# A change to a kernel

A Trainium2 kernel in raw Bass. Each change is traced through the code before it is run; then its result is given, and at the end why.

## The inputs

From the reference program:

~~~python
kernel_name = 'mk_macaron_d1_jaxref_r8_043eac'
_drawn_inputs = setup_inputs
def setup_inputs(seed: int=0):
    np.random.seed(seed)
    _w = jnp.asarray
    def _L0_attn_setup():
        import jax, jax.numpy as jnp
        import numpy as np
        from jax import lax
        N_EMBD = 128
        N_HEAD = 16
        HEAD_DIM = N_EMBD // N_HEAD
        EPS = 1e-06
        B, T = (4, 256)
        def _feature_map(x):
            return jax.nn.elu(x) + 1.0
        key = jax.random.key(seed)
        ks = jax.random.split(key, 5)
        scale = 1.0 / np.sqrt(N_EMBD)
        return {'x': jax.random.normal(ks[0], (B, T, N_EMBD), jnp.float32), 'W_attn': jax.random.normal(ks[1], (N_EMBD, 3 * N_EMBD), jnp.float32) * scale, 'b_attn': jax.random.normal(ks[2], (3 * N_EMBD,), jnp.float32) * 0.01, 'W_proj': jax.random.normal(ks[3], (N_EMBD, N_EMBD), jnp.float32) * scale, 'b_proj': jax.random.normal(ks[4], (N_EMBD,), jnp.float32) * 0.01}
    _L0_attn_in = _L0_attn_setup()
    def _L0_ffn_setup():
        import jax, jax.numpy as jnp
        import numpy as np
        B, S = (4, 64)
        H = 128
        I = 352
        E = 8
        K = 2
        IS = 176
        key = jax.random.key(seed)
        ks = jax.random.split(key, 8)
        def init(k, shape, fan_in):
            return (jax.random.normal(k, shape, jnp.float32) / np.sqrt(fan_in)).astype(jnp.float32)
        return {'hidden_states': jax.random.normal(ks[0], (B, S, H), jnp.float32), 'gate_w': init(ks[1], (H, E), H), 'Wg': init(ks[2], (E, H, I), H), 'Wu': init(ks[3], (E, H, I), H), 'Wd': init(ks[4], (E, I, H), I), 'Sg': init(ks[5], (H, IS), H), 'Su': init(ks[6], (H, IS), H), 'Sd': init(ks[7], (IS, H), IS)}
    _L0_ffn_in = _L0_ffn_setup()
    _d = {'L0_attn_x': _L0_attn_in['x'], 'L0_attn_W_attn': _L0_attn_in['W_attn'], 'L0_attn_b_attn': _L0_attn_in['b_attn'], 'L0_attn_W_proj': _L0_attn_in['W_proj'], 'L0_attn_b_proj': _L0_attn_in['b_proj'], 'L0_ffn_gate_w': _L0_ffn_in['gate_w'], 'L0_ffn_Wg': _L0_ffn_in['Wg'], 'L0_ffn_Wu': _L0_ffn_in['Wu'], 'L0_ffn_Wd': _L0_ffn_in['Wd'], 'L0_ffn_Sg': _L0_ffn_in['Sg'], 'L0_ffn_Su': _L0_ffn_in['Su'], 'L0_ffn_Sd': _L0_ffn_in['Sd']}
    _x0 = _d['L0_attn_x']
    _d['L0_attn_x'] = jax.random.normal(jax.random.fold_in(jax.random.key(seed), 1), (32, 256, 128), dtype=_x0.dtype)
    del _x0
    return _d
def setup_inputs(seed=0):
    import zlib
    import numpy as np
    out = dict(_drawn_inputs(seed))
    spreads = {}
    factors = {'L0_attn_b_attn': 3.526, 'L0_attn_b_proj': 3.795}
    for name, (base, spread) in spreads.items():
        noise = np.random.default_rng([zlib.crc32(name.encode()), seed]).standard_normal(out[name].shape)
        drawn = base * np.exp(spread * noise) if base else spread * noise
        out[name] = jnp.asarray(drawn.astype(out[name].dtype))
    for name, factor in factors.items():
        out[name] = (out[name] * factor).astype(out[name].dtype)
    return out
~~~

## The kernel

This version passes the check below. Parts that the changes do not touch are left out, as marked.

~~~python
from contextlib import ExitStack
import concourse.bass as bass
from concourse import mybir
F32, F16, I32, U32 = mybir.dt.float32, mybir.dt.float16, mybir.dt.int32, mybir.dt.uint32
ALU = mybir.AluOpType
ACT = mybir.ActivationFunctionType
AX = mybir.AxisListType
P = 128
D = 128
E = 8
K = 2
FI = 352
FS = 176
B, S = 32, 256
T = B * S
TILE = P
NJ = 4
GT = NJ * TILE
NG = T // GT
HEADS, HD = 16, 8
BLK = 256
HALVES = BLK // P
NBLK = T * K // BLK + E
NC = 3
FP = NC * P
SC = 2
UNITS = SC * 2
SW = FS // SC
REGION = T + BLK
ROWS = E * REGION + E * BLK
WORDS = 130
NOTOK = float(1 << 20)
SX, SWT, SH, SY, SBIAS = 10, 8, 2, 4, 10
EPS_LN, EPS_DEN = 1e-5, 1e-6
VD = HD + 1
KVW = HEADS * HD * VD
PHASES = 5
LAST = 4
def macaron(nc, x, w_attn, b_attn, w_proj, b_proj, gate_w, wg, wu, wd, sg, su, sd, out):
    ctx = ExitStack()
    with ctx:
        def sb(name, shape, dt=F32):
            return ctx.enter_context(nc.sbuf_tensor(name, shape, dt))
        def ps(name, shape, dt=F32):
            return ctx.enter_context(nc.psum_tensor(name, shape, dt))
        def sem(name):
            return ctx.enter_context(nc.semaphore(name))
        routed = nc.dram_tensor("routed_rows", (ROWS, WORDS), F32).ap()
        result = nc.dram_tensor("expert_results", (K * T, D), F32).ap()
        X = sb("X", [P, T // P * D])
        PR = sb("PR", [P, NG * NJ * K])
        WG = sb("WG", [P, 2, E * FP], F16)
        WU = sb("WU", [P, 2, E * FP], F16)
        WD = sb("WD", [P, 2, E * NC * D], F16)
        GW = sb("GW", [P, 2, E], F16)
        SGW = sb("SGW", [P, 2, FS], F16)
        SUW = sb("SUW", [P, 2, FS], F16)
        SDW = sb("SDW", [P, 2, SC * D], F16)
        AW = sb("AW", [P, 2, 3 * D], F16)
        PW = sb("PW", [P, 2, D], F16)
        WSIZE = E * NC * D
        space = sb("space", [P, 3 * WSIZE])
        expert_w = [space[:, w * WSIZE:(w + 1) * WSIZE] for w in range(3)]
        taken = [0]
        def reused(pattern, **sizes):
            n, at = 1, taken[0]
            for size in sizes.values():
                n *= size
            taken[0] += n
            return space[:, at:at + n].rearrange(pattern, **sizes)
        small_w = sb("small_w", [P, 2 * FS + SC * D + 4 * D + E])
        bias_f = sb("bias_f", [P, 4 * D])
        bias_l = sb("bias_l", [P, 4 * D], F16)
        bias = sb("bias", [P, 4 * D], F16)
        rows_a = sb("rows_a", [P, P], F16)
        rows_p = sb("rows_p", [P, P], F16)
        ident = sb("ident", [P, P], F16)
        before = sb("before", [P, P], F16)
        ones16 = sb("ones16", [P, P], F16)
        upto = sb("upto", [P, P])
        ones32 = sb("ones32", [P, P])
        expert_no = sb("expert_no", [P, NJ, E])
        block_no = sb("block_no", [P, NBLK])
        base = sb("base", [P, E])
        base_i = sb("base_i", [P, E], I32)
        region0 = sb("region0", [P, E])
        pad_rows = sb("pad_rows", [P, HALVES, WORDS])
        xn = sb("xn", [P, 2, NJ, D])
        stats = sb("stats", [P, 2, NJ, 6])
        mv = sb("mv", [P, 2, NJ, 2])
        var = sb("var", [P, 2, NJ])
        rstd = sb("rstd", [P, 2, NJ])
        shift = sb("shift", [P, 2, NJ])
        newton = sb("newton", [P, 2, NJ])
        row = [sb(f"row{u}", [P, NJ, WORDS]) for u in range(2)]
        xT = [sb(f"xT{u}", [P, 2, GT], F16) for u in range(2)]
        lg = sb("lg", [P, NJ, E])
        top = sb("top", [P, NJ, E])
        which = sb("which", [P, NJ, E], U32)
        margin = sb("margin", [P, NJ])
        pick = sb("pick", [P, K, NJ, E])
        chosen = sb("chosen", [P, NJ, E], F16)
        posb = sb("posb", [P, NJ, E])
        pk = sb("pk", [P, K, NJ, E])
        th = sb("th", [P, NJ])
        dstf = [sb(f"dstf{u}", [P, K, NJ]) for u in range(2)]
        dstc = sb("dstc", [P, K, NJ])
        idx = [sb(f"idx{u}", [P, K, NJ], U32) for u in range(2)]
        ssil = sb("ssil", [SW, SC, GT])
        sh32 = sb("sh32", [SW, SC, GT])
        shT = sb("shT", [SW, 2, SC, GT], F16)
        nb = sb("nb", [P, E])
        nbi = sb("nbi", [P, E], I32)
        cum = sb("cum", [P, E])
        past = sb("past", [P, NBLK, E])
        eb = sb("eb", [P, NBLK])
        startb = sb("startb", [P, NBLK])
        rowf = sb("rowf", [P, NBLK])
        row_i = sb("row_i", [P, NBLK], I32)
        exp_i = sb("exp_i", [P, NBLK], I32)
        xe = [sb(f"xe{u}", [P, HALVES, WORDS]) for u in range(2)]
        eT = [sb(f"eT{u}", [P, 2, BLK], F16) for u in range(2)]
        esil = [sb(f"esil{u}", [P, NC * BLK]) for u in range(2)]
        eh32 = [sb(f"eh32{u}", [P, NC * BLK]) for u in range(2)]
        ehT = [sb(f"ehT{u}", [P, 2, NC, BLK], F16) for u in range(2)]
        ey = [sb(f"ey{u}", [P, HALVES, D]) for u in range(2)]
        second = sb("second", [P, 2, HALVES])
        places = sb("places", [P, NBLK * HALVES])
        eidx = [sb(f"eidx{u}", [P, HALVES], U32) for u in range(2)]
        carrier = sb("carrier", [P, 2])
        Y = [reused("p (k j d) -> p k j d", k=K, j=NJ, d=D) for u in range(2)]
        YL = [space[:, u * K * GT:(u + 1) * K * GT].rearrange("p (k j d) -> p k j d", k=K, j=NJ) for u in range(LAST)]
        xa = sb("xa", [P, 2, NJ, D], F16)
        xaT = sb("xaT", [P, 2, GT], F16)
        relu = reused("p (q a d) -> p q a d", q=2, a=2, d=2 * D)
        expo = sb("expo", [P, 2, 2, 2 * D])
        qk = sb("qk", [P, 2, 2, 2 * D])
        val = sb("val", [P, 2, 2, HEADS, VD])
        kv = reused("p (q a w) -> p q a w", q=2, a=2, w=KVW)
        prod = sb("prod", [P, 2, KVW])
        num = reused("p (j h v) -> p j h v", j=NJ, h=HEADS, v=VD)
        rden = sb("rden", [P, NJ, HEADS])
        y32 = reused("p (j d) -> p j d", j=NJ, d=D)
        ya = sb("ya", [P, 2, NJ, D], F16)
        yaT = sb("yaT", [P, 2, GT], F16)
        is_row = sb("is_row", [P, 2])
        ffn = [0]
        PSUM = ps("PSUM", [P, 8 * 512])
        def bank(n, m=1):
            return PSUM[:, 512 * n:512 * (n + m)]
        PT = bank(0).bitcast(F16)
        PL = bank(1)
        PG = [bank(2), bank(3)]
        PO = bank(4)
        KV0 = (3 * 512 - KVW) // 2
        PKV = bank(5, 3)[:, KV0:KV0 + KVW]
        PE_T = bank(7).bitcast(F16)
        PE_Y = bank(6)
        s_small_weights, s_first_tokens, s_tokens = sem("s_small_weights"), sem("s_first_tokens"), sem("s_tokens")
        s_filled, s_constants, s_weights_low, s_weights_high = sem("s_filled"), sem("s_constants"), sem("s_weights_low"), sem("s_weights_high")
        s_expert_weights, s_bias_zeroed = [sem(f"s_expert_weights{w}") for w in range(3)], sem("s_bias_zeroed")
        s_phase = sem("s_phase")
        s_norm_high, s_norm_low, s_norm_turned, s_xT = sem("s_norm_high"), sem("s_norm_low"), sem("s_norm_turned"), sem("s_xT")
        s_logits, s_chosen, s_positions, s_placed_rows = sem("s_logits"), sem("s_chosen"), sem("s_positions"), sem("s_placed_rows")
        s_margin, s_tanh = sem("s_margin"), sem("s_tanh")
        s_shared_products, s_shared_silu, s_shared_hidden, s_shared_high, s_shared_low, s_shared_out, s_shared_added = (
            sem("s_shared_products"), sem("s_shared_silu"), sem("s_shared_hidden"), sem("s_shared_high"), sem("s_shared_low"), sem("s_shared_out"), sem("s_shared_added"))
        s_scattered = [sem("s_scattered0"), sem("s_scattered1")]
        s_row_ends, s_padded = sem("s_row_ends"), sem("s_padded")
        s_block_rows = [sem("s_block_rows0"), sem("s_block_rows1")]
        s_block_turned, s_block_T, s_block_products, s_block_silu, s_block_hidden, s_block_high, s_block_low, s_block_out, s_block_results, s_block_places = (
            sem("s_block_turned"), sem("s_block_T"), sem("s_block_products"), sem("s_block_silu"), sem("s_block_hidden"), sem("s_block_high"), sem("s_block_low"),
            sem("s_block_out"), sem("s_block_results"), sem("s_block_places"))
        s_carrier = sem("s_carrier")
        s_results = [sem("s_results0"), sem("s_results1")]
        s_Y = [sem("s_Y0"), sem("s_Y1")]
        s_YL = [sem(f"s_YL{u}") for u in range(LAST)]
        s_combined, s_weighed, s_deviations = sem("s_combined"), sem("s_weighed"), sem("s_deviations")
        s_attn_high, s_attn_low, s_attn_turned, s_xaT = sem("s_attn_high"), sem("s_attn_low"), sem("s_attn_turned"), sem("s_xaT")
        s_qkv_products, s_qkv_parts, s_features, s_outer, s_running_sums, s_sums_read = (
            sem("s_qkv_products"), sem("s_qkv_parts"), sem("s_features"), sem("s_outer"), sem("s_running_sums"), sem("s_sums_read"))
        s_y, s_y_high, s_y_low, s_y_turned, s_yaT, s_projected, s_attention_added = (
            sem("s_y"), sem("s_y_high"), sem("s_y_low"), sem("s_y_turned"), sem("s_yaT"), sem("s_projected"), sem("s_attention_added"))
        s_stored = sem("s_stored")
        def wait(eng, s, v):
            if not isinstance(v, int) or v > 0:
                eng.wait_ge(s, v)
        def phase_end(eng, n):
            eng.drain().then_inc(s_phase, 1)
            eng.wait_ge(s_phase, PHASES * n)
        def pairs(eng, first, last, step, tail=2):
            step(first, 0)
            step(first + 1, 1)
            with eng.Fori(0, (last - first - 2 - tail) // 2) as i:
                step(i * 2 + (first + 2), 0)
                step(i * 2 + (first + 3), 1)
            for n in range(last - tail, last):
                step(n, n % 2)
        def streams_of(eng, step):
            step(-2, 0, False, False, True, False)
            step(-1, 1, False, True, True, False)
            step(0, 0, True, True, True, False)
            with eng.Fori(0, (NG - 4) // 2) as i:
                step(i * 2 + 1, 1, True, True, True, True)
                step(i * 2 + 2, 0, True, True, True, True)
            step(NG - 3, 1, True, True, True, True)
            step(NG - 2, 0, True, True, False, True)
            step(NG - 1, 1, True, False, False, True)
            step(NG, 0, False, False, False, True)
        def slot(n, u):
            return u if ffn[0] == 0 else 0
        def cols(n, width, at=0, size=None):
            return bass.ds(n * width + at, width if size is None else size)
        def X3(n):
            return X[:, cols(n, GT)].rearrange("p (j d) -> p j d", j=NJ)
        block = ctx.enter_context(nc.Block())
        @block.sync
        def _(sp):
            def tokens(ap, g):
                return ap[g * GT:(g + 1) * GT, :].rearrange("(j p) d -> p j d", p=P)
            sp.dma_start(X3(0), tokens(x, 0)).then_inc(s_first_tokens, 16)
            sp.dma_start(X3(1), tokens(x, 1)).then_inc(s_first_tokens, 16)
            o = 0
            for w, n in ((gate_w, E), (sg, FS), (su, FS), (w_attn, 3 * D), (w_proj, D)):
                sp.dma_start(small_w[:, o:o + n], w).then_inc(s_small_weights, 16)
                o += n
            for c in range(SC):
                sp.dma_start(small_w[0:SW, o:o + D], sd[c * SW:(c + 1) * SW, :]).then_inc(s_small_weights, 16)
# ... lines 229 to 243 left out
            def pads(f):
                wait(sp, s_row_ends, f + 1)
                ends = nc.values_load_multi_w_load_instructions(base_i[0:1, :], engines=[sp.engine], min_val=0,
                                                                max_val=(E - 1) * REGION + T,
                                                                skip_runtime_bounds_check_because="counts of tokens")[1]
                for at in ends:
                    sp.dma_start(routed[bass.ds(at, BLK), :].rearrange("(h p) w -> p h w", p=P),
                                 pad_rows[:, :, :]).then_inc(s_padded, 16)
                sp.wait_ge(s_padded, 16 * (E * (f + 2)))
            def load_block(f):
                def step(n, u):
                    m = n - f * NBLK
                    wait(sp, s_block_T, n - 1)
                    wait(sp, s_block_places, n - 1)
                    at = sp.value_load(row_i[0:1, bass.ds(m, 1)], min_val=0, max_val=ROWS - BLK)
                    sp.dma_start(xe[u][:, :, :], routed[bass.ds(at, BLK), :].rearrange("(h p) w -> p h w", p=P)
                                 ).then_inc(s_block_rows[u], 16)
                return step
            def results(g, k):
                return result[bass.ds(g * GT + k * T, GT), :].rearrange("(j p) d -> p j d", p=P)
            def load_results(g, u):
                wait(sp, s_combined, g - 1)
                for k in range(K):
                    sp.dma_start(Y[u][:, k, :, :], results(g, k)).then_inc(s_Y[u], 16)
            def load_last(g, u):
                for k in range(K):
                    sp.dma_start(YL[u][:, k, :, :], results(g, k)).then_inc(s_YL[u], 16)
# ... lines 271 to 276 left out
                phase_end(sp, 2 * f + 1)
                pairs(sp, f * NBLK, (f + 1) * NBLK, load_block(f))
                phase_end(sp, 2 * f + 2)
                if f == 0:
                    pairs(sp, 0, NG, load_results)
            def store(g):
                sp.wait_ge(s_combined, g + (NG + 1))
                sp.dma_start(out[bass.ds(g * GT, GT), :].rearrange("(j p) d -> p j d", p=P), X3(g)).then_inc(s_stored, 16)
            for u in range(LAST):
                load_last(u, u)
            with sp.Fori(0, NG // LAST - 1) as i:
                for u in range(LAST):
                    store(i * LAST + u)
                    load_last(i * LAST + (LAST + u), u)
            for u in range(LAST):
                store(NG - LAST + u)
            sp.wait_ge(s_stored, 16 * NG)
        @block.gpsimd
        def _(pool):
            pool.memset(bias_f[:, :], 0.0)
            pool.drain().then_inc(s_bias_zeroed, 1)
            pool.memset(ones16[:, :], 1.0)
            pool.memset(rows_a[:, :], 0.0)
            pool.memset(rows_p[:, :], 0.0)
            pool.memset(ones32[:, :], 1.0)
            pool.memset(ident[:, :], 0.0)
            pool.memset(is_row[:, :], 0.0)
            pool.memset(pad_rows[:, :, :], 0.0)
            pool.drain()
            pool.memset(pad_rows[:, :, WORDS - 2:WORDS - 1], NOTOK)
            pool.memset(rows_a[0:2, :], 2.0 ** (SX + SWT - SBIAS))
            pool.memset(rows_p[0:2, :], 2.0 ** (SY + SWT - SBIAS))
            pool.drain().then_inc(s_filled, 1)
            pool.affine_select(out=ident[:, :], in_=ident[:, :], compare_op=ALU.not_equal, fill=1.0, base=0,
                               pattern=[[-1, P]], channel_multiplier=1)
            pool.affine_select(out=before[:, :], in_=ones16[:, :], compare_op=ALU.is_gt, fill=0.0, base=0,
                               pattern=[[1, P]], channel_multiplier=-1)
            pool.affine_select(out=upto[:, :], in_=ones32[:, :], compare_op=ALU.is_ge, fill=0.0, base=0,
                               pattern=[[1, P]], channel_multiplier=-1)
            pool.affine_select(out=is_row[:, :], in_=is_row[:, :], compare_op=ALU.not_equal, fill=1.0, base=0,
                               pattern=[[-1, 2]], channel_multiplier=1)
            pool.iota(expert_no[:, :, :], [[0, NJ], [1, E]], base=0, channel_multiplier=0,
                      allow_small_or_imprecise_dtypes=True)
            pool.iota(block_no[:, :], [[1, NBLK]], base=0, channel_multiplier=0,
                      allow_small_or_imprecise_dtypes=True)
            pool.iota(region0[:, :], [[REGION, E]], base=0, channel_multiplier=0,
                      allow_small_or_imprecise_dtypes=True)
            for u in range(2):
                pool.iota(row[u][:, :, WORDS - 2], [[TILE, NJ]], base=u * GT, channel_multiplier=1,
                          allow_small_or_imprecise_dtypes=True)
            pool.drain().then_inc(s_constants, 1)
            def scatter(n, u):
                pool.wait_ge(s_placed_rows, n + 1)
                pool.tensor_tensor(dstc[:, :, :], dstf[u][:, :, :],
                                   ones32[:, 0:K * NJ].rearrange("p (k j) -> p k j", k=K), ALU.mult)
                pool.drain()
                pool.tensor_copy(idx[u][:, :, :], dstc[:, :, :])
                pool.drain()
                for k in range(K):
                    for j in range(NJ):
                        pool.indirect_dma_start(routed, bass.IndirectOffsetOnAxis(ap=idx[u][:, k, j:j + 1], axis=0),
                                                row[u][:, j, :], None).then_inc(s_scattered[u], 16)
            def results(n, u):
                pool.wait_ge(s_block_results, n + 1)
                pool.tensor_tensor(carrier[:, u:u + 1], ones32[:, 0:1], ones32[:, 0:1], ALU.mult).then_inc(s_carrier, 1)
                for h in range(HALVES):
                    pool.indirect_dma_start(result, bass.IndirectOffsetOnAxis(ap=eidx[u][:, h:h + 1], axis=0),
                                            ey[u][:, h, :], None, bounds_check=K * T - 1, oob_is_err=False
                                            ).then_inc(s_results[u], 16)
            def low(n, dst, slot, high, s_high, s_low):
                pool.wait_ge(s_high, n + 1)
                pool.tensor_tensor(dst, xn[:, slot, :, :], high, ALU.subtract).then_inc(s_low, 1)
            def outer(m, q, a):
                pool.wait_ge(s_features, m * 2 + (q + 1))
                k4 = qk[:, q, a, D:2 * D].rearrange("p (h i j) -> p h i j", h=HEADS, j=1).to_broadcast([P, HEADS, HD, VD])
                v4 = val[:, q, a, :, :].rearrange("p h (i j) -> p h i j", i=1).to_broadcast([P, HEADS, HD, VD])
                pool.tensor_tensor(kv[:, q, a, :].rearrange("p (h i j) -> p h i j", h=HEADS, i=HD), k4, v4, ALU.mult
                                   ).then_inc(s_outer, 1)
            def combine(g, u):
                pool.wait_ge(s_weighed, g - 1)
                for k in range(K):
                    pool.tensor_tensor(X3(g), X3(g), Y[u][:, k, :, :], ALU.add)
                    last = pool.drain()
                last.then_inc(s_combined, 1)
            def row_low(n, u):
                low(n, row[u][:, :, D // 2:D].bitcast(F16), slot(n, u), row[u][:, :, 0:D // 2].bitcast(F16), s_norm_high, s_norm_low)
            for f in range(2):
                ffn[0] = f
                if f == 0:
                    pairs(pool, 0, NG, scatter)
                else:
                    def step(m, u, route, attend, ready, settle):
                        if attend:
                            outer(m + 1, 1, 0)
                        if ready and not (isinstance(m, int) and m in (-2, NG - 3)):
                            combine(m + 3, 1 - u)
                        if route:
                            row_low(m + NG, u)
                        if attend:
                            outer(m + 1, 1, 1)
                        if ready:
                            low(m + 2, xa[:, 1, :, :], 1, xa[:, 0, :, :], s_attn_high, s_attn_low)
                        if settle:
                            scatter(m + (NG - 1), 1 - u)
                        if ready:
                            outer(m + 2, 0, 0)
                            outer(m + 2, 0, 1)
                    for q in range(2):
                        pool.memset(val[:, q, :, :, HD:VD], 1.0)
                    streams_of(pool, step)
                for u in range(2):
# ... lines 388 to 394 left out
        def _(act):
            def part(dst, src):
                act.activation(dst, src, ACT.Copy, scale=float(2 ** SWT))
            def expert_weights(n):
                act.wait_ge(s_expert_weights[n], 16 if n < 2 else 16 * NC)
                if n < 2:
                    W = (WG, WU)[n]
# ... lines 402 to 408 left out
            def normalize(slot, g):
                xs = X3(g)
                for j in range(NJ):
                    act.activation(xn[:, slot, j, :], xs[:, j, :], ACT.Identity, scale=rstd[:, slot, j:j + 1],
                                   bias=shift[:, slot, j:j + 1])
                act.drain()
            def norm(n, u, g):
                act.wait_ge(s_deviations, n - u + 2 if ffn[0] == 0 else g + (NG + 3))
                normalize(slot(n, u), g)
            def high(n, u):
                wait(act, s_scattered[u], (n - u) * (16 * K * NJ // 2))
                act.activation(row[u][:, :, 0:D // 2].bitcast(F16), xn[:, slot(n, u), :, :], ACT.Copy).then_inc(s_norm_high, 1)
            def evacuate(n, u):
                act.wait_ge(s_norm_turned, n + 1)
                act.activation(xT[u][:, :, :], PT[:, :].rearrange("p (a t) -> p a t", a=2), ACT.Copy).then_inc(s_xT, 1)
            def shared_silu(n, c, h):
                act.wait_ge(s_shared_products, n * UNITS + (c * 2 + h + 1))
                act.activation(ssil[:, c, h * GT // 2:(h + 1) * GT // 2], PG[h][0:SW, 0:GT // 2], ACT.Silu,
                               scale=2.0 ** -(SX + SWT)).then_inc(s_shared_silu, 1)
            def shared_high(n):
                act.wait_ge(s_shared_hidden, n * UNITS + UNITS)
                wait(act, s_shared_out, n)
                act.activation(shT[:, 0, :, :], sh32[:, :, :], ACT.Copy).then_inc(s_shared_high, 1)
            def tanh(n):
                act.wait_ge(s_margin, n + 1)
                act.activation(th[:, :], margin[:, :], ACT.Tanh, scale=0.5 * 2.0 ** -(SX + SWT)).then_inc(s_tanh, 1)
            def norm_high(m):
                act.wait_ge(s_deviations, m + (NG + 1))
                normalize(1, m)
                act.activation(xa[:, 0, :, :], xn[:, 1, :, :], ACT.Copy).then_inc(s_attn_high, 1)
            def norm_evacuate(m):
                act.wait_ge(s_attn_turned, m + 1)
                act.activation(xaT[:, :, :], PT[:, :].rearrange("p (a t) -> p a t", a=2), ACT.Copy).then_inc(s_xaT, 1)
            def features(m, q, a):
                act.wait_ge(s_qkv_products, m * NJ + (2 * q + a + 1))
                z = PG[a]
                act.activation(relu[:, q, a, :], z[:, 0:2 * D], ACT.Relu, scale=2.0 ** -(SX + SWT))
                act.activation(expo[:, q, a, :], z[:, 0:2 * D], ACT.Exp, scale=2.0 ** -(SX + SWT))
                act.activation(val[:, q, a, :, 0:HD], z[:, 2 * D:3 * D].rearrange("p (h j) -> p h j", h=HEADS), ACT.Copy,
                               scale=2.0 ** -(SX + SWT)).then_inc(s_qkv_parts, 1)
            def weigh(g, u):
                act.wait_ge(s_Y[u], (g - u) * (16 * K // 2) + 16 * K)
                for k in range(K):
                    for j in range(NJ):
                        last = act.activation(Y[u][:, k, j, :], Y[u][:, k, j, :], ACT.Copy,
                                              scale=PR[:, cols(g, NJ * K, j * K + k, 1)])
                last.then_inc(s_weighed, 1)
            def weigh_last(g, u):
                act.wait_ge(s_YL[u], (g - u) * (16 * K // LAST) + 16 * K)
                for j in range(NJ):
                    last = act.activation(YL[u][:, 1, j, :], YL[u][:, 1, j, :], ACT.Copy,
                                          scale=PR[:, cols(g, NJ * K, j * K + 1, 1)])
                last.then_inc(s_weighed, 1)
            def y_high(m):
                act.wait_ge(s_y, m + 1)
                act.activation(ya[:, 0, :, :], y32[:, :, :], ACT.Copy, scale=float(2 ** SY)).then_inc(s_y_high, 1)
            def y_evacuate(m):
                act.wait_ge(s_y_turned, m + 1)
                act.activation(yaT[:, :, :], PT[:, :].rearrange("p (a t) -> p a t", a=2), ACT.Copy).then_inc(s_yaT, 1)
            def silu(n, u):
                act.wait_ge(s_block_products, n + 1)
                act.activation(esil[u][:, :], PSUM[:, 1536 * u:1536 * u + 768], ACT.Silu,
                               scale=2.0 ** -(SX + SWT)).then_inc(s_block_silu, 1)
            def hi(n, u):
                act.wait_ge(s_block_hidden, n + 1)
                act.activation(ehT[u][:, 0, :, :], eh32[u][:, :].rearrange("p (c t) -> p c t", c=NC), ACT.Copy
                               ).then_inc(s_block_high, 1)
            def results(n, u):
                act.wait_ge(s_block_out, n + 1)
                wait(act, s_results[u], res_value(n, u))
                wait(act, s_carrier, n - 1)
                act.activation(eidx[u][:, :], places[:, cols(n - ffn[0] * NBLK, HALVES)], ACT.Copy)
                act.activation(ey[u][:, :, :], PE_Y[:, 0:BLK].rearrange("p (h d) -> p h d", h=HALVES), ACT.Copy,
                               scale=0.5 * 2.0 ** -(SH + SWT)).then_inc(s_block_results, 1)
            def res_value(n, u):
                return (n - u) * (16 * HALVES // 2)
            def experts(f):
                n0, n1 = f * NBLK, (f + 1) * NBLK
                def step(n, u):
                    silu(n, u)
                    hi(n - 1, 1 - u)
                    results(n - 2, u)
# ... lines 491 to 575 left out
        def _(pe):
            def product(dst, a, b, start=True, stop=True):
                pe.matmul(dst, a[0], b[0], start=start, stop=False)
                pe.matmul(dst, a[0], b[1], start=False, stop=False)
                return pe.matmul(dst, a[1], b[0], start=False, stop=stop)
            def transpose_group(src, s):
                for part in range(2):
                    for j in range(NJ):
                        mm = pe.transpose(PT[:, part * GT + j * P:part * GT + (j + 1) * P], src(part, j), ident[:, :])
                mm.then_inc(s, 1)
            def transposes(n, u, m=None):
                pe.wait_ge(s_norm_low, n + 1)
                if m is None:
                    wait(pe, s_xT, n)
                else:
                    pe.wait_ge(s_yaT, m + 1)
                transpose_group(lambda part, j: row[u][:, j, part * D // 2:(part + 1) * D // 2].bitcast(F16), s_norm_turned)
            def logits(n, u):
                pe.wait_ge(s_xT, n + 1)
                for j in range(NJ):
                    t = slice(j * P, (j + 1) * P)
                    for a, b in ((0, 0), (0, 1), (1, 0), (1, 1)):
                        mm = pe.matmul(PL[:, j * E:(j + 1) * E], xT[u][:, a, t], GW[:, b, :], start=(a + b == 0), stop=(a + b == 2))
                mm.then_inc(s_logits, 1)
            def gate_up(n, u, c, h, last=False):
                i = c * 2 + h
                if c == 1 or ffn[0] == 0 or last:
                    wait(pe, s_shared_hidden, n * UNITS + (i - 1))
                w = slice(c * SW, (c + 1) * SW)
                t = slice(h * GT // 2, (h + 1) * GT // 2)
                xh = [xT[u][:, a, t] for a in range(2)]
                product(PG[h][0:SW, 0:GT // 2], [SGW[:, 0, w], SGW[:, 1, w]], xh)
                product(PG[h][0:SW, GT // 2:GT], [SUW[:, 0, w], SUW[:, 1, w]], xh).then_inc(s_shared_products, 1)
            def positions(n):
                pe.wait_ge(s_chosen, n + 1)
                pos = PL[:, 64:64 + (NJ + 1) * E]
                ch = chosen[:, :, :].rearrange("p j e -> p (j e)")
                pe.matmul(pos[:, 0:NJ * E], before[:, :], ch, start=True, stop=False, skip_group_check=True)
                for d in range(1, NJ + 1):
                    mm = pe.matmul(pos[:, d * E:(NJ + 1) * E], ones16[:, :], ch[:, 0:(NJ + 1 - d) * E], start=False,
                                   stop=(d == NJ), skip_group_check=True)
                mm.then_inc(s_positions, 1)
            def down(n, m=None):
                pe.wait_ge(s_shared_low, n + 1)
                if m is None:
                    wait(pe, s_shared_added, n)
                else:
                    pe.wait_ge(s_attention_added, m + 1)
# ... lines 624 to 630 left out
            def attention_transposes(m):
                pe.wait_ge(s_attn_low, m + 1)
                if not isinstance(m, int) or m > 1:
                    pe.wait_ge(s_xT, m + (NG - 1))
                transpose_group(lambda part, j: xa[:, part, j, :], s_attn_turned)
            def qkv_products(m, q, a):
                j = 2 * q + a
                if q == 0:
# ... lines 639 to 641 left out
                    else:
                        wait(pe, s_qkv_parts, m * NJ)
                else:
                    pe.wait_ge(s_qkv_parts, m * NJ + (a + 1))
# ... lines 646 to 649 left out
            def running_sums(m, q, a):
                j = 2 * q + a
                pe.wait_ge(s_outer, m * NJ + (j + 1))
                wait(pe, s_sums_read, m * NJ + j)
                for lo, hi in ((0, 512 - KV0), (512 - KV0, 1024 - KV0), (1024 - KV0, KVW)):
                    mm = pe.matmul(PKV[:, lo:hi], upto[:, :], kv[:, q, a, lo:hi], start=True, stop=(a == 0))
                    if a:
                        mm = pe.matmul(PKV[:, lo:hi], ones32[:, :], kv[:, q, 0, lo:hi], start=False, stop=True)
                mm.then_inc(s_running_sums, 1)
            def y_transposes(m, ready):
                pe.wait_ge(s_y_low, m + 1)
                if ready:
                    pe.wait_ge(s_xaT, m + 2)
                transpose_group(lambda part, j: ya[:, part, j, :], s_y_turned)
            def project(m):
                pe.wait_ge(s_yaT, m + 1)
                if not isinstance(m, int) or m > 1:
                    pe.wait_ge(s_shared_added, m + (NG - 1))
                for j in range(NJ):
                    t = slice(j * P, (j + 1) * P)
                    pe.matmul(PO[:, j * D:(j + 1) * D], rows_p[:, :], bias[:, 3 * D:4 * D], start=True, stop=False)
                    mm = product(PO[:, j * D:(j + 1) * D], [yaT[:, 0, t], yaT[:, 1, t]], [PW[:, 0, :], PW[:, 1, :]],
                                 start=False)
                mm.then_inc(s_projected, 1)
            def block_transposes(n, u):
                pe.wait_ge(s_block_rows[u], (n - u) * 8 + 16)
                wait(pe, s_block_T, n)
                for part in range(2):
                    for h in range(HALVES):
                        at = part * BLK + h * P
                        mm = pe.transpose(PE_T[:, at:at + P],
                                          xe[u][:, h, part * D // 2:(part + 1) * D // 2].bitcast(F16), ident[:, :])
                mm.then_inc(s_block_turned, 1)
            def experts_of(m, count):
                return nc.values_load_multi_w_load_instructions(exp_i[0:1, bass.ds(m, count)], engines=[pe.engine],
                                                                min_val=0, max_val=E - 1,
                                                                skip_runtime_bounds_check_because="tables() clamps them")[1]
            def block_gate_up(n, u, e):
                pe.wait_ge(s_block_T, n + 1)
                wait(pe, s_block_hidden, n - 1)
                for W, o in ((WG, 0), (WU, NC * BLK)):
                    for c in range(NC):
                        w = [W[:, a, bass.ds(e * FP + c * P, P)] for a in range(2)]
                        at = 1536 * u + o + c * BLK
                        mm = product(PSUM[:, at:at + BLK], w, [eT[u][:, 0, :], eT[u][:, 1, :]])
                mm.then_inc(s_block_products, 1)
            def block_down(n, u, e):
                pe.wait_ge(s_block_low, n + 1)
                wait(pe, s_block_results, n)
                for h in range(HALVES):
                    t = slice(h * P, (h + 1) * P)
                    for c in range(NC):
                        w = [WD[:, a, bass.ds(e * (NC * D) + c * D, D)] for a in range(2)]
                        mm = product(PE_Y[:, h * D:(h + 1) * D], [ehT[u][:, 0, c, t], ehT[u][:, 1, c, t]], w,
                                     start=(c == 0), stop=(c == NC - 1))
                mm.then_inc(s_block_out, 1)
            def experts(f):
                n0, n1 = f * NBLK, (f + 1) * NBLK
                def step(n, u, e, e_down=None, ahead=True):
                    if ahead:
                        block_transposes(n + 1, 1 - u)
                    block_gate_up(n, u, e)
                    if e_down is not None:
                        block_down(n - 2, u, e_down)
# ... lines 714 to 726 left out
            def keep_warm(count):
                for _ in range(count):
                    pe.matmul(bank(0)[:, 0:3 * D], ident[:, :], AW[:, 0, :], start=True, stop=True)
# ... lines 730 to 743 left out
            def streams(m, u, route, attend, ready, settle):
# ... lines 745 to 759 left out
                if route:
                    transposes(n, u, m)
                    if settle:
                        pe.wait_ge(s_placed_rows, n)
                    logits(n, u)
                if ready:
# ... lines 766 to 802 left out
        def _(dve):
            def low(dst, src, high, scale):
                return dve.scalar_tensor_tensor(out=dst, in0=src, scalar=float(2 ** scale), in1=high,
                                                op0=ALU.mult, op1=ALU.subtract)
            def e3(ap, n):
                return ap.rearrange("p (e i) -> p e i", e=E)[:, :, 0:n]
# ... lines 809 to 813 left out
            def expert_weights(n):
                dve.wait_ge(s_weights_high, n + 2)
                if n < 2:
                    W = (WG, WU)[n]
# ... lines 818 to 823 left out
            def moments(slot, g):
                xs = X3(g)
                for j in range(NJ):
                    dve.bn_stats(stats[:, slot, j, :], xs[:, j, :])
                dve.drain()
                for j in range(NJ):
                    dve.bn_aggr(mv[:, slot, j, :], stats[:, slot, j, :])
            def deviations(count):
                v, y, a = var[:, :, :], rstd[:, :, :], newton[:, :, :]
                dve.drain()
                dve.tensor_scalar(v, mv[:, :, :, 1], EPS_LN, 2.0 ** (-2 * SX), ALU.add, ALU.mult)
                dve.drain()
                dve.tensor_single_scalar(a.bitcast(I32), v.bitcast(I32), 1, ALU.arith_shift_right)
                dve.drain()
                dve.tensor_scalar(y.bitcast(I32), a.bitcast(I32), -1.0, float(0x5f3759df), ALU.mult, ALU.add)
                dve.drain()
                for _ in range(3):
                    dve.tensor_tensor(a, y, y, ALU.mult)
                    dve.drain()
                    dve.scalar_tensor_tensor(out=a, in0=a, scalar=-0.5, in1=v, op0=ALU.mult, op1=ALU.mult)
                    dve.drain()
                    dve.scalar_tensor_tensor(out=y, in0=a, scalar=1.5, in1=y, op0=ALU.add, op1=ALU.mult)
                    dve.drain()
                dve.scalar_tensor_tensor(out=shift[:, :, :], in0=mv[:, :, :, 0], scalar=-1.0, in1=y, op0=ALU.mult,
                                         op1=ALU.mult).then_inc(s_deviations, count)
            def choose(n, u, g):
                dve.wait_ge(s_logits, n + 1)
                dve.tensor_copy(lg[:, :, :], PL[:, 0:NJ * E].rearrange("p (j e) -> p j e", j=NJ))
                dve.drain()
                for j in range(NJ):
                    dve.max(top[:, j, :], lg[:, j, :])
                dve.drain()
                for j in range(NJ):
                    dve.max_index(which[:, j, :], top[:, j, :], lg[:, j, :])
                dve.tensor_tensor(margin[:, :], top[:, :, 0], top[:, :, 1], ALU.subtract).then_inc(s_margin, 1)
                dve.drain()
                dve.tensor_tensor(pick[:, :, :, :],
                                  expert_no[:, :, :].rearrange("p (k j) e -> p k j e", k=1).to_broadcast([P, K, NJ, E]),
                                  which[:, :, 0:K].rearrange("p j (k e) -> p k j e", e=1).to_broadcast([P, K, NJ, E]),
                                  ALU.is_equal)
                dve.tensor_copy(row[u][:, :, WORDS - 1], which[:, :, 0])
                if not isinstance(n, int) or n >= 2:
                    dve.tensor_scalar(row[u][:, :, WORDS - 2], row[u][:, :, WORDS - 2], float(2 * GT), None, ALU.add)
                dve.drain()
                dve.tensor_tensor(chosen[:, :, :], pick[:, 0, :, :], pick[:, 1, :, :], ALU.add).then_inc(s_chosen, 1)
            def place(n, u, g):
                dve.wait_ge(s_positions, n + 1)
                pos = PL[:, 64:64 + (NJ + 1) * E].rearrange("p (j e) -> p j e", j=NJ + 1)
                bj = base[:, :].rearrange("p (j e) -> p j e", j=1).to_broadcast([P, NJ, E])
                dve.tensor_tensor(posb[:, :, :], pos[:, 0:NJ, :], bj, ALU.add)
                dve.drain()
                dve.tensor_tensor(base[:, :], base[:, :], pos[:, NJ, :], ALU.add)
                pb = posb[:, :, :].rearrange("p (k j) e -> p k j e", k=1).to_broadcast([P, K, NJ, E])
                dve.tensor_tensor(pk[:, :, :, :], pick[:, :, :, :], pb, ALU.mult)
                dve.drain()
                dve.tensor_reduce(dstf[u][:, :, :], pk[:, :, :, :], AX.X, ALU.add).then_inc(s_placed_rows, 1)
            def probabilities(n, g):
                dve.wait_ge(s_tanh, n + 1)
                pr = PR[:, cols(g, NJ * K)].rearrange("p (j k) -> p j k", k=K)
                for k in range(K):
                    dve.tensor_scalar(pr[:, :, k], th[:, :], 0.5 - k, 0.5, ALU.mult, ALU.add)
            def shared(n, c, h):
                dve.wait_ge(s_shared_silu, n * UNITS + (c * 2 + h + 1))
                t = slice(h * GT // 2, (h + 1) * GT // 2)
                dve.scalar_tensor_tensor(out=sh32[:, c, t], in0=PG[h][0:SW, GT // 2:GT], scalar=2.0 ** (SH - SX - SWT),
                                         in1=ssil[:, c, t], op0=ALU.mult, op1=ALU.mult).then_inc(s_shared_hidden, 1)
            def shared_low(n):
                dve.wait_ge(s_shared_high, n + 1)
                low(shT[:, 1, :, :], sh32[:, :, :], shT[:, 0, :, :], 0).then_inc(s_shared_low, 1)
            def shared_add(n, g):
                dve.wait_ge(s_shared_out, n + 1)
                xg = X[:, cols(g, GT)]
                dve.scalar_tensor_tensor(out=xg, in0=PO[:, :], scalar=0.5 * 2.0 ** -(SH + SWT), in1=xg,
                                         op0=ALU.mult, op1=ALU.add).then_inc(s_shared_added, 1)
            def ends():
                dve.drain()
                dve.tensor_copy(base_i[:, :], base[:, :]).then_inc(s_row_ends, 1)
            def tables():
                dve.tensor_tensor(nb[:, :], base[:, :], region0[:, :], ALU.subtract)
                dve.drain()
                dve.tensor_scalar(nb[:, :], nb[:, :], float(BLK - 1), None, ALU.add)
                dve.drain()
                dve.tensor_copy(nbi[:, :], nb[:, :])
                dve.drain()
                dve.tensor_single_scalar(nbi[:, :], nbi[:, :], BLK.bit_length() - 1, ALU.arith_shift_right)
                dve.drain()
                dve.tensor_copy(nb[:, :], nbi[:, :])
                dve.drain()
                dve.tensor_copy(cum[:, 0:1], nb[:, 0:1])
                for e in range(1, E):
                    dve.drain()
                    dve.tensor_tensor(cum[:, e:e + 1], cum[:, e - 1:e], nb[:, e:e + 1], ALU.add)
                dve.drain()
                dve.tensor_tensor(past[:, :, :], block_no[:, :].rearrange("p (b e) -> p b e", e=1).to_broadcast([P, NBLK, E]),
                                  cum[:, :].rearrange("p (b e) -> p b e", b=1).to_broadcast([P, NBLK, E]), ALU.is_ge)
                dve.drain()
                dve.tensor_reduce(eb[:, :], past[:, :, :], AX.X, ALU.add)
                dve.drain()
                dve.tensor_tensor(past[:, :, :], past[:, :, :],
                                  nb[:, :].rearrange("p (b e) -> p b e", b=1).to_broadcast([P, NBLK, E]), ALU.mult)
                dve.drain()
                dve.tensor_reduce(startb[:, :], past[:, :, :], AX.X, ALU.add)
                dve.drain()
                dve.tensor_tensor(rowf[:, :], block_no[:, :], startb[:, :], ALU.subtract)
                dve.drain()
                dve.tensor_scalar(startb[:, :], eb[:, :], float(REGION), None, ALU.mult)
                dve.drain()
                dve.scalar_tensor_tensor(out=rowf[:, :], in0=rowf[:, :], scalar=float(BLK), in1=startb[:, :],
                                         op0=ALU.mult, op1=ALU.add)
                dve.tensor_scalar(eb[:, :], eb[:, :], float(E - 1), None, ALU.min)
                dve.drain()
# ... lines 935 to 937 left out
            def block_mult(n, u):
                dve.wait_ge(s_block_silu, n + 1)
                at = 1536 * u + NC * BLK
                dve.scalar_tensor_tensor(out=eh32[u][:, :], in0=PSUM[:, at:at + NC * BLK], scalar=2.0 ** (SH - SX - SWT),
                                         in1=esil[u][:, :], op0=ALU.mult, op1=ALU.mult).then_inc(s_block_hidden, 1)
            def block_in(n, u, m):
                dve.wait_ge(s_block_turned, n + 1)
                dve.tensor_copy(eT[u][:, :, :], PE_T[:, 0:2 * BLK].rearrange("p (a t) -> p a t", a=2)).then_inc(s_block_T, 1)
                dve.tensor_scalar(second[:, u, :], xe[u][:, :, WORDS - 1], eb[:, bass.ds(m, 1)], float(T),
                                  ALU.not_equal, ALU.mult)
                dve.drain()
                dve.tensor_tensor(places[:, cols(m, HALVES)], second[:, u, :], xe[u][:, :, WORDS - 2], ALU.add).then_inc(s_block_places, 1)
            def block_low(n, u):
                dve.wait_ge(s_block_high, n + 1)
                low(ehT[u][:, 1, :, :], eh32[u][:, :].rearrange("p (c t) -> p c t", c=NC), ehT[u][:, 0, :, :], 0
                    ).then_inc(s_block_low, 1)
            def experts(f):
                n0, n1 = f * NBLK, (f + 1) * NBLK
                def step(n, u, ahead=True):
                    if ahead:
                        block_in(n + 1, 1 - u, n + 1 - n0)
                    block_low(n - 1, 1 - u)
                    block_mult(n, u)
# ... lines 961 to 972 left out
            def combine_first(g):
                dve.wait_ge(s_Y[g], 16 * K)
                xs = X3(g)
                for k in range(K):
                    for j in range(NJ):
                        dve.scalar_tensor_tensor(out=xs[:, j, :], in0=Y[g][:, k, j, :],
                                                 scalar=PR[:, cols(g, NJ * K, j * K + k, 1)], in1=xs[:, j, :],
                                                 op0=ALU.mult, op1=ALU.add)
                    last = dve.drain()
                last.then_inc(s_combined, 1)
            def combine_last(g, u):
                dve.wait_ge(s_YL[u], (g - u) * (16 * K // LAST) + 16 * K)
                xs = X3(g)
                for j in range(NJ):
                    dve.scalar_tensor_tensor(out=xs[:, j, :], in0=YL[u][:, 0, j, :], scalar=PR[:, cols(g, NJ * K, j * K, 1)],
                                             in1=xs[:, j, :], op0=ALU.mult, op1=ALU.add)
                dve.drain()
                dve.wait_ge(s_weighed, g + (NG - 1))
                dve.tensor_tensor(xs, xs, YL[u][:, 1, :, :], ALU.add).then_inc(s_combined, 1)
            def features(m, q):
                dve.wait_ge(s_qkv_parts, m * NJ + (2 * q + 2))
                dve.scalar_tensor_tensor(out=qk[:, q, :, :], in0=expo[:, q, :, :], scalar=1.0, in1=relu[:, q, :, :],
                                         op0=ALU.min, op1=ALU.add).then_inc(s_features, 1)
            def attend(m, q, a):
                j = 2 * q + a
                dve.wait_ge(s_running_sums, m * NJ + (j + 1))
                q4 = qk[:, q, a, 0:D].rearrange("p (h i j) -> p h i j", h=HEADS, j=1).to_broadcast([P, HEADS, HD, VD])
                dve.tensor_tensor(prod[:, a, :].rearrange("p (h i j) -> p h i j", h=HEADS, i=HD),
                                  PKV[:, :].rearrange("p (h i j) -> p h i j", h=HEADS, i=HD), q4, ALU.mult).then_inc(s_sums_read, 1)
                dve.drain()
                dve.tensor_reduce(num[:, j, :, :], prod[:, a, :].rearrange("p (h i j) -> p h j i", h=HEADS, i=HD),
                                  AX.X, ALU.add)
            def divide(m):
                dve.drain()
                dve.tensor_scalar(rden[:, :, :], num[:, :, :, HD], EPS_DEN, None, ALU.add)
                dve.drain()
                dve.reciprocal(rden[:, :, :], rden[:, :, :])
                dve.drain()
                dve.tensor_tensor(y32[:, :, :].rearrange("p j (h i) -> p j h i", h=HEADS), num[:, :, :, 0:HD],
                                  rden[:, :, :].rearrange("p j (h i) -> p j h i", i=1).to_broadcast([P, NJ, HEADS, HD]),
                                  ALU.mult).then_inc(s_y, 1)
            def y_low(m):
                dve.wait_ge(s_y_high, m + 1)
                low(ya[:, 1, :, :], y32[:, :, :], ya[:, 0, :, :], SY).then_inc(s_y_low, 1)
            def attention_add(m):
                dve.wait_ge(s_projected, m + 1)
                xg = X[:, cols(m, GT)]
                dve.scalar_tensor_tensor(out=xg, in0=PO[:, :], scalar=2.0 ** -(SY + SWT), in1=xg, op0=ALU.mult,
                                         op1=ALU.add).then_inc(s_attention_added, 1)
                dve.drain()
            dve.wait_ge(s_first_tokens, 32)
            def row_low(n, u):
                dve.wait_ge(s_norm_high, n + 1)
                dve.tensor_tensor(row[u][:, :, D // 2:D].bitcast(F16), xn[:, slot(n, u), :, :],
                                  row[u][:, :, 0:D // 2].bitcast(F16), ALU.subtract).then_inc(s_norm_low, 1)
# ... lines 1028 to 1070 left out
            dve.drain()
            dve.tensor_scalar(bias_l[:, :], bias_l[:, :], is_row[:, 1:2], None, ALU.mult)
            dve.drain()
            dve.scalar_tensor_tensor(out=bias[:, :], in0=bias[:, :], scalar=is_row[:, 0:1], in1=bias_l[:, :],
                                     op0=ALU.mult, op1=ALU.add)
            dve.drain().then_inc(s_weights_low, 1)
            dve.tensor_copy(base[:, :], region0[:, :])
# ... lines 1078 to 1133 left out
            for u in range(2):
                dve.tensor_scalar(row[u][:, :, WORDS - 2], row[u][:, :, WORDS - 2], float(-T), None, ALU.add)
            combine_first(0)
            moments(1, 0)
# ... lines 1138 to 1144 left out
_INS = ['L0_attn_x', 'L0_attn_W_attn', 'L0_attn_b_attn', 'L0_attn_W_proj', 'L0_attn_b_proj', 'L0_ffn_gate_w',
        'L0_ffn_Wg', 'L0_ffn_Wu', 'L0_ffn_Wd', 'L0_ffn_Sg', 'L0_ffn_Su', 'L0_ffn_Sd']
def kernel(**inputs):
# ... lines 1148 to 1153 left out
    for name in _INS:
# ... lines 1155 to 1158 left out
        args.append(nc.dram_tensor(f"in_{name}_dram", a.shape, _mybir.dt.from_np(a.dtype), kind="ExternalInput").ap())
    args.append(nc.dram_tensor("out_0_dram", (T, D), _mybir.dt.float32, kind="ExternalOutput").ap())
# ... lines 1161 to 1164 left out
~~~

## The check

Each version is built for the chip and then run in the instruction-level simulator with its race detector on. The run must end, and the outputs must be finite and agree with the reference within bounds. A version can fail by a data race, a semaphore race, a deadlock, NaN or inf, wrong values, a read of memory that it has not written, or a refusal by the build. The simulator fills memory that was never written with NaN and refuses most reads of bytes that still belong to an earlier tile.

## Change 1, to the kernel above

~~~diff
--- before.py
+++ after.py
@@ -103,8 +103,6 @@
         posb = sb("posb", [P, NJ, E])
         pk = sb("pk", [P, K, NJ, E])
         th = sb("th", [P, NJ])
-        dstf = [sb(f"dstf{u}", [P, K, NJ]) for u in range(2)]
-        dstc = sb("dstc", [P, K, NJ])
         idx = [sb(f"idx{u}", [P, K, NJ], U32) for u in range(2)]
         ssil = sb("ssil", [SW, SC, GT])
         sh32 = sb("sh32", [SW, SC, GT])
@@ -128,6 +126,7 @@
         places = sb("places", [P, NBLK * HALVES])
         eidx = [sb(f"eidx{u}", [P, HALVES], U32) for u in range(2)]
         carrier = sb("carrier", [P, 2])
+        ticket = sb("ticket", [P, 2])
         Y = [reused("p (k j d) -> p k j d", k=K, j=NJ, d=D) for u in range(2)]
         YL = [space[:, u * K * GT:(u + 1) * K * GT].rearrange("p (k j d) -> p k j d", k=K, j=NJ) for u in range(LAST)]
         xa = sb("xa", [P, 2, NJ, D], F16)
@@ -327,11 +326,7 @@
             pool.drain().then_inc(s_constants, 1)
             def scatter(n, u):
                 pool.wait_ge(s_placed_rows, n + 1)
-                pool.tensor_tensor(dstc[:, :, :], dstf[u][:, :, :],
-                                   ones32[:, 0:K * NJ].rearrange("p (k j) -> p k j", k=K), ALU.mult)
-                pool.drain()
-                pool.tensor_copy(idx[u][:, :, :], dstc[:, :, :])
-                pool.drain()
+                pool.tensor_tensor(ticket[:, u:u + 1], ones32[:, 0:1], ones32[:, 0:1], ALU.mult)
                 for k in range(K):
                     for j in range(NJ):
                         pool.indirect_dma_start(routed, bass.IndirectOffsetOnAxis(ap=idx[u][:, k, j:j + 1], axis=0),
@@ -876,7 +871,7 @@
                 pb = posb[:, :, :].rearrange("p (k j) e -> p k j e", k=1).to_broadcast([P, K, NJ, E])
                 dve.tensor_tensor(pk[:, :, :, :], pick[:, :, :, :], pb, ALU.mult)
                 dve.drain()
-                dve.tensor_reduce(dstf[u][:, :, :], pk[:, :, :, :], AX.X, ALU.add).then_inc(s_placed_rows, 1)
+                dve.tensor_reduce(idx[u][:, :, :], pk[:, :, :, :], AX.X, ALU.add).then_inc(s_placed_rows, 1)
             def probabilities(n, g):
                 dve.wait_ge(s_tanh, n + 1)
                 pr = PR[:, cols(g, NJ * K)].rearrange("p (j k) -> p j k", k=K)
~~~

### Trace

1. The hunks, in order.
 - Allocations: `dstf` (two [P, K, NJ] tiles) and `dstc` go; `idx[u]` stays U32.
 - `ticket`, [P, 2] F32, is added.
 - `scatter`: the multiply into `dstc`, the copy into `idx[u]` and two `pool.drain()` go. One `tensor_tensor` into `ticket[:, u:u + 1]` comes in, without a drain or an increment.
 - `place`: the DVE reduce writes `idx[u]` instead of `dstf[u]`, still incrementing `s_placed_rows`.

2. Space: the removed tiles are 3 × 8 × 4 = 96 bytes per partition and the new one is 8. The total shrinks.

3. Are the index values right? `pk` holds one nonzero per (k, j) row: a position plus a region base. The largest is below ROWS = 8·8448 + 8·256 = 69632, under 2^24, so the fp32 arithmetic inside DVE is exact. Conversion to U32 takes place at the output instead of in the Pool copy. The values are non-negative integers, so rounding mode is irrelevant. Output shape [P, K, NJ] matches `idx[u]`. The output is four bytes wide and in SBUF. The Trainium skill does not say that such an output is illegal; a builder check on integer accumulation cannot be settled here.

4. Does each DMA read the new indices? `scatter(n, u)` waits `s_placed_rows >= n + 1`, and the increment sits on the reduce itself, so completion is carried. In the second ffn, `scatter(m + (NG - 1), 1 - u)` waits on the running count. The first read follows the first write.

5. Can DVE overwrite `idx[0]` for n = 2 while the eight DMAs of n = 0 still use it? Formerly Pool wrote it. `high(2, 0)` waits `s_scattered[0] >= 2 * (16*8//2) = 128`, which is 8 × 16, the full count for n = 0. Then `s_norm_high`, `s_norm_low`, `s_norm_turned`, `s_xT`, `s_logits`, `s_chosen` and `s_positions` lead to `place(2, 0)`. For n = 3, u = 1 the value is again 128 on the other semaphore. A middle trip, n = 8, needs 512 = four scatters (0, 2, 4, 6). The overwrite is ordered by that chain.

6. Which other accesses leaned on the removed drains? `row[u]` columns WORDS-2 and WORDS-1 are written by DVE in `choose` before `s_placed_rows`, with a `dve.drain()` between. `row_low` and `low` carry their own increments. `combine` has its own drains, and `outer` carries `s_outer`. Nothing printed depended on the drains apart from `dstc` and `idx`, which are gone from Pool.

7. The new `ticket` instruction reads `ones32[:, 0:1]`, written by Pool memset before `pool.drain().then_inc(s_filled, 1)`. The inputs are therefore initialised, and SBUF operands of one partition range are legal on Pool.

8. What orders successive writes of the same `ticket` column? In the first ffn Pool runs `pairs(pool, 0, NG, scatter)`, NG = 16. Scatter 0 writes column 0, scatter 1 column 1, scatter 2 column 0 again, and so on through the Fori to scatters 14 and 15. Between scatter 0 and scatter 2 the queue holds DMA issues and `wait_ge` on `s_placed_rows`. The ticket write increments nothing and no drain follows it. The chain of step 5 starts from the DMAs' completions, and a DMA completion reports that transfer, not an earlier Pool compute instruction. So no semaphore says that ticket write 0 has ended before write 2 starts.

9. Compare the similar instruction in `results`. Its `carrier[:, u:u + 1]` write carries `.then_inc(s_carrier, 1)`, and ACT does `wait(act, s_carrier, n - 1)` before `s_block_results`, on which Pool waits for write n. At n = 2 that requires carrier write 0 complete. `eidx` and `ey` are already protected by `s_results[u]`, so this wait's visible service is precisely the carrier rewrite. The overlapping memsets of `pad_rows` and `rows_a` are likewise separated by `pool.drain()`. The ticket has neither.

10. Does Pool queue order close it? The Trainium skill's GPSIMD page says consecutive Pool instructions are not a barrier between cores; each core does its own share in turn. On the same partitions the two equal values 1.0 would do no harm to the result. A race detector that asks for completion between overlapping accesses still sees an unordered write pair.

11. Weighing: index values, first read and reuse of `idx[u]` close through `s_placed_rows` and `s_scattered`. No wait loses its increment, so no hang is visible. The remaining defect is the rewrite of `ticket[:, 0]` at scatter 2, undrained and unsignalled, reached on every schedule. The forecast is a reported data race; the residual doubts are a detector that accepts same-queue writes and a builder check on the U32 reduce.

Verdict before the run: it fails with a data race (chance of passing: 32 in 100).

### Result

The version was refused by the build.

~~~text
ValueError: Not accumulating in float32! This might be a precision bug. Fix or silence `with nc.allow_low_precision(reason=...):`
  line 1074, in _: pairs(dve, 0, NG, first_ffn, tail=4)
  line 191, in pairs: step(first, 0)
  line 1029, in first_ffn: place(n, u, n)
  line 874, in place: dve.tensor_reduce(idx[u][:, :, :], pk[:, :, :, :], AX.X, ALU.add).then_inc(s_placed_rows, 1)
~~~

## Trying a fix

The message refuses a sum whose output is not float32. Its lowest frame, line 874, is the `tensor_reduce` in `place`. Lines 1029, 191 and 1074 show that this is the first step of `pairs`, at n = 0. Change 1 redirected that `ALU.add` reduce from the F32 tile `dstf[u]` to `idx[u]`, which is U32. Exact sums below 2^24 do not matter, since the build looks at the output type. A repair must sum in F32 and convert separately on DVE, with a drain between and the `s_placed_rows` increment on the conversion. This keeps the conversion off Pool and leaves the check alone. The other printed reduces write F32 tiles. Step 8's unfenced rewrite of `ticket` is a separate slip, so one Pool drain goes there.

~~~diff
--- before.py
+++ after.py
@@ -104,4 +104,5 @@
         pk = sb("pk", [P, K, NJ, E])
         th = sb("th", [P, NJ])
+        dstf = sb("dstf", [P, K, NJ])
         idx = [sb(f"idx{u}", [P, K, NJ], U32) for u in range(2)]
         ssil = sb("ssil", [SW, SC, GT])
@@ -328,4 +329,5 @@
                 pool.wait_ge(s_placed_rows, n + 1)
                 pool.tensor_tensor(ticket[:, u:u + 1], ones32[:, 0:1], ones32[:, 0:1], ALU.mult)
+                pool.drain()
                 for k in range(K):
                     for j in range(NJ):
@@ -872,5 +874,7 @@
                 dve.tensor_tensor(pk[:, :, :, :], pick[:, :, :, :], pb, ALU.mult)
                 dve.drain()
-                dve.tensor_reduce(idx[u][:, :, :], pk[:, :, :, :], AX.X, ALU.add).then_inc(s_placed_rows, 1)
+                dve.tensor_reduce(dstf[:, :, :], pk[:, :, :, :], AX.X, ALU.add)
+                dve.drain()
+                dve.tensor_copy(idx[u][:, :, :], dstf[:, :, :]).then_inc(s_placed_rows, 1)
             def probabilities(n, g):
                 dve.wait_ge(s_tanh, n + 1)
~~~

The reduce is F32 again, and the copy that carries the increment makes `idx[u]` complete before Pool issues its DMAs. One `dstf` suffices, because drains in the next `choose` and `place` separate the copy from the next reduce. It takes 32 bytes against the 96 removed, and no semaphore count changes. The reuse of `idx[u]` rests on the `s_scattered` chain in step 5, part of it through left-out callers. That is the main risk, and a small one. Chance of passing: 88 in 100.

The patched version passed the check.

The pass confirms that an F32 sum with a separate DVE conversion builds and gives right values; it was not run on a chip. The patch cures the fault. It gives up the direct reduce into `idx[u]`, returns a drain to Pool's `scatter`, and gives up any overlap of the `ticket` write with the DMA issues. No run tested that drain alone. Dropping `ticket`, which no printed line reads, would remove the rewrite but not the build refusal, and it was not tried. The separate conversion on DVE is also not the only repair, as "must" above suggests: the original kernel passed with the conversion on Pool, and the message offers `nc.allow_low_precision`, which was not tried.

## Why change 1 failed

The rule comes from the message: an adding reduce must have a float32 output unless low precision is explicitly allowed. It is a rule on the output type, not on the size of the values.

Before the change the F32 tiles `dstf[u]` met it, and Pool's `tensor_copy` made the integers afterwards. With the sum back in F32 and the conversion on DVE, the version builds and passes.

On a chip. The build refuses this version, so no program exists and nothing reaches a chip.

The trace in hindsight. Step 3 went wrong. It worked out that the sum is exact and then left "a builder check on integer accumulation" as unsettled. Exact values do not answer a check on types. The printed reduces with `ALU.add` show the contrast: `dstf[u]`, `eb`, `startb` and `num` are all F32 tiles, and in the original kernel a separate `tensor_copy` on Pool makes the integers of `idx[u]`.

Step 11 ranked the `ticket` race first and kept the builder check as a residual doubt, though a build refusal precedes any run. The rewrite of steps 8 to 10 was never simulated undrained, so the predicted race is neither confirmed nor refuted. The patched version puts `pool.drain()` between `ticket` write 0 and write 2. The arithmetic of steps 2, 3 and 5 stands on recount.

To carry over. When a change points a reduce with `ALU.add` at another tile, check that tile's dtype against the builder's float32 accumulation rule before weighing values or races. Exactness of the sum does not satisfy that rule; a float32 output or an explicit `nc.allow_low_precision` is what the message asks for.
